# A change to a kernel

A Trainium2 kernel in raw Bass. Each change is traced through the code before it is run; then its result is given, and at the end why.

## The inputs

From the reference program:

~~~python
kernel_name = 'mk_conv_attn_hybrid_d2_conv_nchw512_r2_d289b2'
~~~

The reference program's inputs, by name, type and shape:

~~~text
x: float32 [8, 256, 32, 32]
L0_conv_norm_w: float32 [256]
L0_conv_norm_b: float32 [256]
L0_conv_qkv_w: float32 [768, 256]
L0_conv_qkv_b: float32 [768]
L0_conv_proj_w: float32 [256, 256]
L0_conv_proj_b: float32 [256]
L1_attn_W_K: float32 [256, 256]
L1_attn_b_K: float32 [256]
L1_attn_W_Q: float32 [256, 256]
L1_attn_b_Q: float32 [256]
L1_attn_W_V: float32 [256, 256]
L1_attn_b_V: float32 [256]
L1_attn_W_O: float32 [256, 256]
L1_attn_b_O: float32 [256]
L1_ffn_expert_sel: float32 [32, 256]
L1_ffn_keys: float32 [32, 256, 64]
L1_ffn_values: float32 [32, 64, 256]
~~~

## The kernel

This version passes the check below. Parts that the changes do not touch are left out, as marked.

~~~python
from contextlib import ExitStack
import numpy as np
import concourse.bass as bass
from concourse import mybir
ACT = mybir.ActivationFunctionType
ALU = mybir.AluOpType
AX_X = mybir.AxisListType.X
F32 = mybir.dt.float32
F32R = mybir.dt.float32r
BF16 = mybir.dt.bfloat16
P = 128
HALF = 512
HEADS_PER_GROUP = 4
MASKED = -1.0e30
def spread(main, side):
    out, done = [], 0
    for n, step in enumerate(main):
        out.append(step)
        upto = len(side) * (n + 1) // len(main)
        out += side[done:upto]
        done = upto
    return out
def rows_later(steps, by=2):
    out, held = [], []
    for s in steps:
        if s[0] == "row":
            held.append([s, by])
            continue
        out.append(s)
        for h in held:
            h[1] -= 1
        out += [h[0] for h in held if h[1] == 0]
        held = [h for h in held if h[1] > 0]
    return out + [h[0] for h in held]
class Steps:
    def __init__(self, tiles, halves, channel_tiles, expert_tiles):
        self.tiles, self.halves, self.groups, self.experts = tiles, halves, channel_tiles, expert_tiles
    def qk(self, st, g, halves=None):
        out = []
        for hf in range(self.halves) if halves is None else halves:
            out += [("qk", st, g, "q", hf), ("qk", st, g, "k", hf), ("stack", st, g, hf)]
        return out
    def v(self, st):
        return [("v", st, n) for n in range(self.tiles // 2)]
    def top(self, st, g, hf):
        per_half = self.tiles // self.halves
        out = []
        for j in range(HEADS_PER_GROUP):
            out += [("top", st, g, j, i) for i in range(per_half * hf, per_half * (hf + 1))] + [("row", st, g, j, hf)]
        return out
    def mix(self, st, g, hf, wide):
        last = self.tiles // self.halves * (hf + 1) if st else self.tiles
        return [("mix", st, g, hf, k, wide) for k in range(last)]
    def out(self, st, hf):
        return [("out", st, hf, ct) for ct in range(self.groups)]
    def first(self):
        return [("stats",), ("gn",), ("split", 0), ("split", 1)] + self.qk(0, 0) + self.v(0)[:2]
    def experts_of(self, tops):
        ups = [("up", hf, j) for hf in range(self.halves) for j in range(self.experts)]
        steps = spread(ups, tops) if tops else ups
        at = steps.index(("up", 0, self.experts - 1)) + 1
        behind = at + 2 if tops else at
        return steps[:at] + [("lower", 0)] + steps[at:behind] + [("down", 0)] + steps[behind:] + [("lower", 1)]
    def batch(self, experts):
        tops = rows_later(self.top(0, 0, 0) + self.top(0, 0, 1) + self.top(0, 1, 0) + self.top(0, 1, 1))
        if experts:
            steps = self.qk(0, 1, [0]) + [("logits",)] + self.v(0)[2:] + self.qk(0, 1, [1]) + [("inputs",)]
            steps += tops[:3] + [("turn",)] + tops[3:10] + self.experts_of(tops[10:])
        else:
            steps = self.v(0)[2:] + self.qk(0, 1) + tops
        a, b, c, d = (self.mix(0, g, hf, True) for hf in (0, 1) for g in (0, 1))
        steps += a[:1] + ([("down", 1)] if experts else []) + a[1:] + b[:1] + [("norm", 0, 0, 0), b[1], ("div", 0, 0, 0), b[2], ("fin", 0, 0, 0)] + b[3:]
        steps += c[:1] + [("norm", 0, 1, 0), c[1], ("div", 0, 1, 0), c[2], ("fin", 0, 1, 0), c[3]] + self.out(0, 0)
        steps += [c[4], ("lna", 0, 0), c[5], ("lnb", 0, 0), c[6], c[7], ("parts", 0)]
        steps += d[:1] + [("norm", 0, 0, 1), d[1]] + self.qk(1, 0, [0]) + [("div", 0, 0, 1), d[2], ("fin", 0, 0, 1)]
        t = rows_later(self.top(1, 0, 0))
        steps += d[3:5] + spread(d[5:8] + self.v(1)[:2], t)
        e, f, g, h = (self.mix(1, g, hf, hf == g) for hf in (0, 1) for g in (0, 1))
        t = rows_later(self.top(1, 1, 0))
        steps += e[:1] + [("norm", 0, 1, 1)] + self.qk(1, 1, [0]) + [("div", 0, 1, 1), e[1], e[2], ("fin", 0, 1, 1)]
        steps += [e[3]] + t[:3] + self.out(0, 1) + t[3:8] + [("lna", 0, 1)] + t[8:]
        steps += f[:1] + [("norm", 1, 0, 0), ("lnb", 0, 1), f[1], f[2], ("parts", 1), ("div", 1, 0, 0)]
        steps += self.qk(1, 0, [1]) + [("fin", 1, 0, 0)] + self.v(1)[2:]
        steps += spread([f[3]] + self.qk(1, 1, [1]), rows_later(self.top(1, 0, 1)))
        m = [g[1], ("div", 1, 1, 0), g[2], ("fin", 1, 1, 0)] + g[3:]
        t = rows_later(self.top(1, 1, 1))
        steps += g[:1] + [("norm", 1, 1, 0)] + spread(m[:-1], t[:-1]) + [m[-1], t[-1]]
        steps += h[:1] + [("norm", 1, 0, 1), h[1], ("div", 1, 0, 1), h[2], ("fin", 1, 0, 1), ("stats",), h[3]]
        steps += self.out(1, 0) + [("gn",), h[4], ("lna", 1, 0), h[5], ("split", 0), ("lnb", 1, 0), h[6], h[7]]
        steps += [("norm", 1, 1, 1), ("div", 1, 1, 1)] + self.qk(0, 0, [0]) + [("fin", 1, 1, 1)] + self.v(0)[:2]
        steps += self.out(1, 1)
        steps += [("split", 1), ("lna", 1, 1)] + self.qk(0, 0, [1]) + [("lnb", 1, 1)]
        return steps
    def last(self):
        return [("logits",), ("inputs",), ("turn",)] + self.experts_of([]) + [("down", 1)]
LINKS = {"stats": 3, "gn": 8, "div": 2, "lna": 1, "lnb": 5, "logits": 5}
N_CONSTS = 15
def events(steps):
    kinds = {}
    def add(kind, key):
        kinds.setdefault(kind, {})[key] = len(kinds.get(kind, {})) + 1
    turn = {"one": 0, "two": 0}
    def use(bank, key):
        add(f"{bank}{turn[bank] % 2}", key)
        turn[bank] += 1
    for s in steps:
        kind = s[0]
        add(kind, s)
        if kind in ("gn", "qk", "v", "out", "lna", "lnb", "logits", "turn", "up"):
            use("one", s)
        if kind == "mix":
            for n in range(2 if s[5] else HEADS_PER_GROUP):
                use("two" if s[5] else "one", s + (n,))
        if kind in ("top", "row"):
            use("two", s)
        if kind in ("norm", "down"):
            add("acc", s)
        if kind in ("split", "parts", "inputs"):
            add("acts", s)
        if kind == "stack":
            add(f"stacks{s[2]}{s[3]}", s[:3])
        for n in range(LINKS.get(kind, 0)):
            add("link", s + (n,))
    return kinds
def kernel_body(nc: bass.Bass, x, mats, vecs, norm_wb, sel_t, experts, out, w_dram):
    B, C, T = x.shape
    E = sel_t.shape[2]
    H = experts.shape[0] * P // E
    CT = C // P
    NH = T // HALF
    TT = T // P
    PH = HALF // P
    G = HEADS_PER_GROUP
    HD = P // G
    MID = 3 * HD
    ET = E * H // P
    EPT = P // H
    RING = 4
    SCALE = float(HD) ** -0.5
    NORM_GROUP = C // 32
    STACK = 16 * 3
    assert NH == 2 and ET * NH % RING == 0 and 4 * C == T
    plan = Steps(TT, NH, CT, ET)
    SECTIONS = {"first": plan.first(), "head": plan.batch(False), "body": plan.batch(True), "last": plan.last()}
    EVENTS = {name: events(steps) for name, steps in SECTIONS.items()}
    BEFORE = {"first": [], "head": ["first"], "body": ["first", "head"], "last": ["first", "head"]}
    class Section:
        def __init__(self, name, it=None):
            self.name, self.it = name, it
            self.steps, self.no = SECTIONS[name], EVENTS[name]
        def total(self, name, kind):
            return len(EVENTS[name].get(kind, {}))
        def value(self, kind, n, each=1):
            n += sum(self.total(b, kind) for b in BEFORE[self.name])
            if self.name == "body":
                return ((self.it - 1) * self.total("body", kind) + n) * each
            if self.name == "last":
                return ((B - 1) * self.total("body", kind) + n) * each
            return n * each
        def any(self, kind, n):
            value = n + sum(self.total(b, kind) for b in BEFORE[self.name])
            return value + ((B - 1) * self.total("body", kind) if self.name == "last" else 0) > 0
        def bank(self, u):
            return next((b, self.no[b][u]) for b in ("one0", "one1", "two0", "two1") if u in self.no.get(b, {}))
    def cols(st, i):
        return P * (i + 1) if st else T
    def first(st, hf, k):
        return max(0, P * (k - PH * hf)) if st else 0
    def last_tile(st, hf):
        return (PH * (hf + 1) if st else TT) - 1
    def last_mix(sec, s):
        _, st, g, hf = s
        return next(m for m in sec.no["mix"] if m[1:5] == (st, g, hf, last_tile(st, hf)))
    def half(hf):
        return slice(HALF * hf, HALF * hf + HALF)
    with ExitStack() as ctx:
        def sb(name, shape, dt=F32):
            return ctx.enter_context(nc.sbuf_tensor(name, shape, dt))
        def sem(name):
            return ctx.enter_context(nc.semaphore(name))
        w_hi = sb("w_hi", [P, 8, CT, C], F32R)
        w_lo = sb("w_lo", [P, 8, CT, C], F32R)
        bias = sb("bias", [P, 8, CT])
        gnw = sb("gnw", [P, 2, CT])
        sel_w = sb("sel_w", [P, CT, E])
# ... lines 186 to 191 left out
        block_w = sb("block_w", [P, P])
        ones32 = sb("ones32", [P, HD])
        x_in = sb("x_in", [P, CT, T])
        x_res = sb("x_res", [P, CT, T])
        xt = sb("xt", [P, CT, HALF])
        xn = sb("xn", [P, CT, T])
        act_hi = sb("act_hi", [P, CT, T], F32R)
# ... lines 199 to 201 left out
        q_st, k_st = stacks[:, 0, :, :, :], stacks[:, 1, :, :, :]
        v_sb = sb("v_sb", [P, TT, C])
        probs = sb("probs", [P, 2, G, HALF])
        squares = sb("squares", [P, CT, HALF])
        tops = sb("tops", [P, G, TT], BF16)
        rsum = sb("rsum", [P, HALF])
        o_sb = sb("o_sb", [P, HALF])
        var_sb = sb("var_sb", [P, HALF])
        rstd = sb("rstd", [P, HALF])
        st6 = sb("st6", [P, CT, NH, 6])
        mv = sb("mv", [P, CT, 2])
        small = sb("small", [P, 8, CT, 2])
        expert_sb = sb("expert_sb", [P, RING, CT * P + C])
        pad_sel = sb("pad_sel", [P, TT, E + 8])
        top8 = sb("top8", [P, TT, 8])
        w_turn = sb("w_turn", [P, NH, P])
        rtmp = squares[:, 0, :]
        w_tok = squares[:, 0, 0:TT * E].rearrange("p (i e) -> p i e", e=E)
        rest = squares[:, 1, 0:TT * (E + 8)].rearrange("p (i e) -> p i e", e=E + 8)
        gated = probs[:, 0, :, :]
        keys_parts = nat[:, 0, :].rearrange("p (r c) -> p r c", r=4)
        vals_parts = nat[:, 1, :].rearrange("p (r c) -> p r c", r=4)
        gated_hi = nat[:, 2, :].rearrange("p (r t) -> p r t", r=2)
        gated_lo = nat[:, 3, :].rearrange("p (r t) -> p r t", r=2)
        gate_bc = probs[:, 1, :, :]
        ps_two = ctx.enter_context(nc.psum_tensor("ps_two", [P, 2, T], F32))
        ps_one = ctx.enter_context(nc.psum_tensor("ps_one", [P, 2, HALF], F32))
        ps_acc = ctx.enter_context(nc.psum_tensor("ps_acc", [P, 2, HALF], F32))
        passed = sem("passed")
        passed_too = sem("passed_too")
        consts = sem("consts")
        fills = sem("fills")
        weights_in = sem("weights_in")
        weights_hi = sem("weights_hi")
        weights_lo = sem("weights_lo")
        x_loaded = sem("x_loaded")
        bank_full = {b: sem(f"{b}_full") for b in ("one0", "one1", "two0", "two1")}
        bank_read = {b: sem(f"{b}_read") for b in ("one0", "one1", "two0", "two1")}
# ... lines 240 to 245 left out
        xt_ready = sem("xt_ready")
        logged = sem("logged")
        inverse = sem("inverse")
        ln_root = sem("ln_root")
        xn_ready = sem("xn_ready")
        acts_hi = sem("acts_hi")
        acts_lo = sem("acts_lo")
        nat_hi_ready = sem("nat_hi_ready")
        stacked = [[[sem(f"stacked{g}_{hf}_{j}") for j in range(G)] for hf in range(NH)] for g in range(CT)]
        v_ready = sem("v_ready")
        row_ready = sem("row_ready")
        mixed = sem("mixed")
        acc_read = sem("acc_read")
        out_read = sem("out_read")
        att_ready = sem("att_ready")
        att_hi = sem("att_hi")
        att_lo = sem("att_lo")
        squared = sem("squared")
        gates = sem("gates")
        gates_out = sem("gates_out")
        gate_in = [sem(f"gate_in{n}") for n in range(RING)]
        expert_in = [sem(f"expert_in{n}") for n in range(RING)]
        keys_up = sem("keys_up")
        keys_down = sem("keys_down")
        vals_up = sem("vals_up")
# ... lines 271 to 275 left out
        def f(ap):
            return ap.bitcast(F32)
        def run(eng, emit):
            emit(Section("first"), None)
            emit(Section("head"), 0)
            with eng.Fori(1, B) as it:
                emit(Section("body", it), it)
            emit(Section("last"), B)
        block = ctx.enter_context(nc.Block())
        @block.sync
        def _(sp):
            sp.dma_start(x_in[:, :, :], x[0].rearrange("(k p) t -> p k t", p=P)).then_inc(x_loaded, 16)
            sp.dma_start(probs[:, :, :, :].rearrange("p a g t -> p (a g t)"),
                         mats.rearrange("p m k c -> p (m k c)")).then_inc(weights_in, 16)
            sp.dma_start(bias[:, :, :], vecs).then_inc(weights_in, 16)
            sp.dma_start(gnw[:, :, :], norm_wb).then_inc(weights_in, 16)
            sp.dma_start(sel_w[:, :, :], sel_t).then_inc(weights_in, 16)
            def emit(sec, it):
                def hold(semaphore, kind, n, each=1):
                    sp.wait_ge(semaphore, sec.value(kind, n, each))
                    sp.sem_inc(passed, 1)
                def read(u):
                    b, n = sec.bank(u)
                    hold(bank_read[b], b, n)
# ... lines 300 to 332 left out
            last = Section("last")
            sp.wait_ge(gates_out, last.value("turn", 1, 16 * TT))
            for hf in range(NH):
                sp.wait_ge(stored[hf], last.value("turn", 1, 16))
        @block.gpsimd
        def _(pool):
# ... lines 339 to 344 left out
            pool.memset(mean_w[:], 1.0 / C).then_inc(consts, 1)
            pool.memset(ones32[:], 1.0).then_inc(consts, 1)
            pool.wait_ge(consts, 8)
            for m, value in ((ident, 1.0), (ident_bf, 1.0), (minus_bf, -1.0)):
# ... lines 349 to 362 left out
            def emit(sec, it):
                def hold(semaphore, kind, n, each=1):
                    pool.wait_ge(semaphore, sec.value(kind, n, each))
                    pool.sem_inc(passed_too, 1)
                def load_expert(m):
                    pool.dma_start(expert_sb[:, m % RING, :], experts[m % ET]).then_inc(expert_in[m % RING], 16)
                def load_gates(m):
                    hf, j = divmod(m, ET)
                    row = w_dram[EPT * j:EPT * j + EPT, half(hf)]
                    pool.dma_start(gate_bc[:, m % RING, :],
                                   bass.AP(row.tensor, row.offset, [[T, EPT], [0, H], [1, HALF]])
                                   ).then_inc(gate_in[m % RING], 16)
                def lower(m, upper_parts, parts, c, lowered):
                    pool.wait_ge(upper_parts, sec.value("up", m + 1))
                    pool.tensor_tensor(parts[:, 2 + m % 2, :], expert_sb[:, m % RING, c:c + C],
                                       f(parts[:, m % 2, :]), ALU.subtract).then_inc(lowered, 1)
# ... lines 379 to 407 left out
        def _(pe):
            def split(acc, lhs, rhs, start, stop):
                (lh, ll), (rh, rl) = lhs, rhs
                pe.matmul(acc, lh, rh, start=start, stop=False)
                pe.matmul(acc, lh, rl, start=False, stop=False)
                return pe.matmul(acc, ll, rh, start=False, stop=stop)
            def parts(m, k, lo, hi):
                return w_hi[:, m, k, lo:hi], w_lo[:, m, k, lo:hi]
            def expert(both, m, n):
                return both[:, m % 2, P * n:P * n + P], both[:, 2 + m % 2, P * n:P * n + P]
            def acts(k, lo, hi):
                return act_hi[:, k, lo:hi], act_lo[:, k, lo:hi]
            def emit(sec, it):
                def bank(u):
                    b, n = sec.bank(u)
                    if sec.any(b, n - 1):
                        pe.wait_ge(bank_read[b], sec.value(b, n - 1))
                    return (ps_one if b[:3] == "one" else ps_two)[:, int(b[3]), :]
                def filled(mm, u):
                    mm.then_inc(bank_full[sec.bank(u)[0]], 1)
                def read(u):
                    b, n = sec.bank(u)
                    pe.wait_ge(bank_read[b], sec.value(b, n))
                def maxima(s):
                    _, st, g, j, hf = s
                    u = ("top", st, g, j, PH * hf + PH - 1)
                    others = [("top", st, g, j, i) for i in range(PH * hf, PH * hf + PH - 1)]
                    others = [o for o in others if sec.bank(o)[0] != sec.bank(u)[0]]
                    return others[-1:] + [u]
                def times_values(s):
                    _, st, g, hf, k, wide = s
                    a = first(st, hf, k)
                    n = 2 if wide else G
                    read(s + (n - 2,))
                    read(s + (n - 1,))
                    if k == 0:
                        if g == 0:
                            pe.wait_ge(v_ready, sec.value("v", sec.no["v"][("v", st, (last_tile(st, hf) - 1) // 2)]))
                        if sec.any("acc", sec.no["acc"][("norm", st, g, hf)] - 1):
                            pe.wait_ge(acc_read, sec.value("acc", sec.no["acc"][("norm", st, g, hf)] - 1))
                        if sec.any("norm", sec.no["norm"][("norm", st, g, hf)] - 1):
                            pe.wait_ge(out_read, sec.value("norm", sec.no["norm"][("norm", st, g, hf)] - 1))
                    for j in range(G):
                        c = P * g + HD * j
                        pe.matmul(ps_acc[HD * j:HD * j + HD, 0, a:HALF], v_sb[:, k, c:c + HD],
                                  probs[:, sec.no["mix"][s] % 2, j, a:HALF],
                                  start=(k == 0), stop=(k == last_tile(st, hf)))
                def sums(s):
                    _, st, g, hf, k, _ = s
                    a = first(st, hf, k)
                    for j in range(G):
                        mm = pe.matmul(ps_acc[HD * j:HD * j + HD, 1, a:HALF], ones32[:],
                                       probs[:, sec.no["mix"][s] % 2, j, a:HALF],
                                       start=(k == 0), stop=(k == last_tile(st, hf)))
                    mm.then_inc(mixed, 1)
                def times_down(hf, j):
                    m = hf * ET + j
                    pe.wait_ge(gated_down, sec.value("up", m + 1))
                    pe.wait_ge(vals_down, sec.value("up", m + 1))
                    if j == 0:
                        pe.wait_ge(acc_read, sec.value("acc", sec.no["acc"][("down", hf)] - 1))
                    for ct in range(CT):
                        mm = split(ps_acc[:, ct, :], expert(vals_parts, m, ct), (gated_hi[:, m % 2, :], gated_lo[:, m % 2, :]),
                                   j == 0, j == ET - 1)
                    mm.then_inc(downed, 1)
                for s in sec.steps:
                    kind = s[0]
                    if kind == "gn":
                        pe.wait_ge(gn_stats, sec.value("gn", sec.no["gn"][s]))
                        filled(pe.matmul(bank(s)[:, 0:2 * CT], block_w[:],
                                         small[:, 0, :, :].rearrange("p k s -> p (k s)"),
                                         start=True, stop=True), s)
                    elif kind == "qk":
                        _, st, g, w, hf = s
                        key = ("parts", hf) if st else ("split", hf)
                        if g == 0:
                            pe.wait_ge(acts_lo, sec.value("acts", sec.no["acts"][key]))
                        acc = bank(s)
                        m = 4 * st + "qk".index(w)
                        for k in range(CT):
                            mm = split(acc, parts(m, k, P * g, P * g + P),
                                       acts(k, HALF * hf, HALF * hf + HALF), k == 0, k == CT - 1)
                        filled(mm, s)
                    elif kind == "v":
                        _, st, n = s
# ... lines 493 to 499 left out
                    elif kind == "top":
# ... lines 501 to 507 left out
                        for c0 in range(0, n_keys, HALF):
# ... lines 509 to 512 left out
                            if diag:
                                mm = pe.matmul(acc[:, c1 - P:c1], ident_bf[:], mask_qk[:], start=False, stop=True)
                        filled(mm, s)
                    elif kind == "row":
                        _, st, g, j, hf = s
                        for u in maxima(s):
                            if sec.bank(u)[0] != sec.bank(s)[0]:
                                read(u)
                        acc = bank(s)
                        for i in range(PH * hf, PH * hf + PH):
                            mm = pe.matmul(acc[MID:MID + 1, P * i:P * i + P], tops[:, j, i:i + 1], minus_bf[:],
                                           start=True, stop=True)
                        filled(mm, s)
                    elif kind == "mix":
                        _, st, g, hf, k, wide = s
                        if k == 0:
                            pe.wait_ge(row_ready, sec.value("row", sec.no["row"][("row", st, g, G - 1, hf)]))
                        a = first(st, hf, k)
                        diag = st == 1 and k >= PH * hf
                        per = 2 if wide else 1
                        for n in range(G // per):
                            if n == G // per // 2 and k > 0:
                                times_values(("mix", st, g, hf, k - 1, wide))
                            u = s + (n,)
                            acc = bank(u)
                            for j in range(per * n, per * n + per):
                                at = acc[:, HALF * (j % per):HALF * (j % per) + HALF]
                                mm = pe.matmul(at[:, a:HALF], k_st[0:MID + 1, g, j, P * k:P * k + P],
                                               q_st[0:MID + 1, g, j, HALF * hf + a:HALF * hf + HALF],
                                               start=True, stop=not diag)
                                if diag:
                                    mm = pe.matmul(at[:, a:a + P], ident_bf[:], mask_kq[:], start=False, stop=True)
                            filled(mm, u)
                        if k > 0:
                            sums(("mix", st, g, hf, k - 1, wide))
                    elif kind == "norm":
                        _, st, g, hf = s
                        times_values(last_mix(sec, s))
                        sums(last_mix(sec, s))
                    elif kind == "out":
                        _, st, hf, ct = s
                        pe.wait_ge(att_lo, sec.value("fin", sec.no["fin"][("fin", st, CT - 1, hf)]))
                        acc = bank(s)
                        for k in range(CT):
                            mm = split(acc, parts(4 * st + 3, k, P * ct, P * ct + P),
                                       acts(k, HALF * hf, HALF * hf + HALF), k == 0, k == CT - 1)
                        filled(mm, s)
                    elif kind == "lna":
                        _, ln, hf = s
                        for ct in range(CT):
                            read(("out", ln, hf, ct))
                        acc = bank(s)
                        for k in range(CT):
                            mm = pe.matmul(acc, mean_w[:], x_res[:, k, half(hf)], start=(k == 0), stop=(k == CT - 1))
                        filled(mm, s)
                    elif kind == "lnb":
                        pe.wait_ge(squared, sec.value("lnb", sec.no["lnb"][s]))
                        acc = bank(s)
                        for k in range(CT):
                            mm = pe.matmul(acc, mean_w[:], squares[:, k, :], start=(k == 0), stop=(k == CT - 1))
                        filled(mm, s)
                    elif kind == "logits":
                        pe.wait_ge(xn_ready, sec.value("lnb", 0))
# ... lines 576 to 610 left out
        def _(act):
            act.preload_act_table_set("natural_log_exp_and_others")
            staged = probs[:, :, :, :].rearrange("p a g t -> p (a g t)")
            act.wait_ge(weights_in, 64)
            act.copy(w_hi[:, :, :, :].rearrange("p m k c -> p (m k c)"), staged).then_inc(weights_hi, 1)
            act.wait_ge(weights_lo, 1)
            def emit(sec, it):
                def full(u):
                    b, n = sec.bank(u)
                    act.wait_ge(bank_full[b], sec.value(b, n))
                    return (ps_one if b[:3] == "one" else ps_two)[:, int(b[3]), :]
                def read(u):
                    b, n = sec.bank(u)
                    act.wait_ge(bank_read[b], sec.value(b, n))
                def done(ins, u):
                    ins.then_inc(bank_read[sec.bank(u)[0]], 1)
                def logarithms():
                    return sec.value("gn", gn_seen) + sec.value("lnb", lnb_seen) + sec.value("div", div_seen)
                def inverse_root(out_, var, ready):
                    act.activation(out_, var, ACT.Ln).then_inc(logged, 1)
                    act.wait_ge(logged, logarithms())
                    act.activation(out_, out_, ACT.Exp, scale=-0.5).then_inc(ready, 1)
                def upper_keys(m):
                    r = m % RING
                    act.wait_ge(expert_in[r], (sec.value("turn", 0) * (NH * ET // RING) + m // RING + 1) * 16)
                    act.copy(keys_parts[:, m % 2, :], expert_sb[:, r, 0:C]).then_inc(keys_up, 1)
                gn_seen = lnb_seen = div_seen = 0
                for s in sec.steps:
                    kind = s[0]
                    if kind == "gn":
                        gn_seen += 1
                        act.wait_ge(gn_var, sec.value("gn", gn_seen))
                        inverse_root(small[:, 5, :, 0], small[:, 4, :, 0], gn_root)
                    elif kind == "split":
                        hf = s[1]
                        act.wait_ge(xt_ready, sec.value("split", sec.no["split"][s]))
                        if sec.name != "first":
                            read(("out", 1, hf, CT - 1))
                        act.copy(act_hi[:, :, half(hf)], xt[:, :, :]).then_inc(acts_hi, 1)
                    elif kind == "qk":
                        _, st, g, w, hf = s
                        acc = full(s)
                        if w == "q":
                            other = 1 - g
                            n = {(0, 0): 2, (0, 1): 0, (1, 0): 1, (1, 1): 1}[(st, g)] if sec.name != "first" else 0
                            for j in range(G):
                                if sec.any(f"stacks{other}{hf}", n):
                                    act.wait_ge(stacked[other][hf][j], sec.value(f"stacks{other}{hf}", n, STACK))
                        m = 4 * st + "qk".index(w)
                        act.activation(nat[:, 2 * "qk".index(w), half(hf)], acc, ACT.Identity,
                                       bias=bias[:, m, g:g + 1]).then_inc(nat_hi_ready, 1)
                    elif kind == "v":
                        _, st, n = s
                        done(act.copy(v_sb[:, 2 * n:2 * n + 2, :].rearrange("p i c -> p (i c)"), full(s)), s)
                        b, number = sec.bank(s)
                        act.wait_ge(bank_read[b], sec.value(b, number))
# ... lines 667 to 669 left out
                        b, n = sec.bank(s)
                        full(s)
                        done(act.copy(q_st[MID:MID + 1, g, j, half(hf)],
                                      ps_two[MID:MID + 1, int(b[3]), half(hf)]), s)
                        act.wait_ge(bank_read[b], sec.value(b, n))
                        act.sem_inc(row_ready, 1)
                    elif kind == "mix":
                        _, st, g, hf, k, wide = s
                        a = first(st, hf, k)
                        n = sec.no["mix"][s]
                        if sec.any("mix", n - 2):
                            act.wait_ge(mixed, sec.value("mix", n - 2))
                        if n <= 2 and sec.name == "body":
                            act.wait_ge(acc_read, sec.value("acc", sec.no["acc"][("down", NH - 1)]))
                        per = 2 if wide else 1
                        for i in range(G // per):
                            acc = full(s + (i,)).rearrange("p (g t) -> p g t", g=per)
                            done(act.activation(probs[:, n % 2, per * i:per * i + per, a:HALF], acc[:, :, a:HALF],
                                                ACT.Exp, scale=SCALE), s + (i,))
                    elif kind == "norm":
                        _, st, g, hf = s
                        act.wait_ge(mixed, sec.value("mix", sec.no["mix"][last_mix(sec, s)]))
                        if sec.any("norm", sec.no["norm"][s] - 1):
                            act.wait_ge(att_ready, sec.value("div", sec.no["norm"][s] - 1))
                        act.copy(o_sb[:], ps_acc[:, 0, :]).then_inc(out_read, 1)
                    elif kind == "div":
                        _, st, g, hf = s
                        if sec.any("lnb", lnb_seen):
                            act.wait_ge(xn_ready, sec.value("lnb", lnb_seen))
                        div_seen += 1
                        act.wait_ge(acc_read, sec.value("acc", sec.no["acc"][("norm",) + s[1:]]))
                        act.activation(rstd[:], rsum[:], ACT.Ln).then_inc(logged, 1)
                        act.wait_ge(logged, logarithms())
                        act.activation(rstd[:], rstd[:], ACT.Exp, scale=-1.0).then_inc(inverse, 1)
                    elif kind == "fin":
                        _, st, g, hf = s
                        act.wait_ge(att_ready, sec.value("div", sec.no["norm"][("norm",) + s[1:]]))
                        act.activation(act_hi[:, g, half(hf)], rsum[:], ACT.Identity,
                                       bias=bias[:, 4 * st + 2, g:g + 1]).then_inc(att_hi, 1)
                    elif kind == "lna":
                        _, ln, hf = s
                        read(s)
                        n = lnb_seen
                        if sec.any("lnb", n):
                            act.wait_ge(squared_read, sec.value("lnb", n))
                        act.activation(squares[:, :, :], xn[:, :, half(hf)], ACT.Square).then_inc(squared, 1)
                    elif kind == "lnb":
# ... lines 717 to 719 left out
                        if sec.any("lnb", lnb_seen - 1):
                            act.wait_ge(xn_ready, sec.value("lnb", lnb_seen - 1))
                        act.wait_ge(att_ready, sec.value("div", div_seen))
                        inverse_root(rstd[:], var_sb[:], ln_root)
                    elif kind == "parts":
# ... lines 725 to 739 left out
                    elif kind == "up":
# ... lines 741 to 747 left out
                        act.copy(gated_hi[:, m % 2, :], gated[:, m % RING, :]).then_inc(gated_up, 1)
                        act.copy(vals_parts[:, m % 2, :], expert_sb[:, m % RING, C:2 * C]).then_inc(vals_up, 1)
                    elif kind == "logits":
                        done(act.activation(w_tok, full(s)[:, 0:TT * E].rearrange("p (i e) -> p i e", e=E),
# ... lines 752 to 754 left out
        def _(dve):
# ... lines 756 to 766 left out
            def emit(sec, it):
                def full(u):
                    b, n = sec.bank(u)
                    dve.wait_ge(bank_full[b], sec.value(b, n))
                    return (ps_one if b[:3] == "one" else ps_two)[:, int(b[3]), :]
                def read(u):
                    b, n = sec.bank(u)
                    dve.wait_ge(bank_read[b], sec.value(b, n))
                def done(ins, u):
                    ins.then_inc(bank_read[sec.bank(u)[0]], 1)
                def lower(m):
                    dve.wait_ge(gated_up, sec.value("up", m + 1))
                    dve.tensor_tensor(gated_lo[:, m % 2, :], gated[:, m % RING, :], f(gated_hi[:, m % 2, :]), ALU.subtract).then_inc(gated_down, 1)
                links = [0]
                def link(ins):
                    links[0] += 1
                    ins.then_inc(linked, 1)
                    dve.wait_ge(linked, sec.value("link", links[0]))
                def refine(y, var, tmp):
                    link(dve.tensor_tensor(tmp, var, y, ALU.mult))
                    link(dve.tensor_tensor(tmp, tmp, y, ALU.mult))
                    link(dve.tensor_scalar(tmp, tmp, -0.5, 1.5, ALU.mult, ALU.add))
                    link(dve.tensor_tensor(y, y, tmp, ALU.mult))
                for s in sec.steps:
                    kind = s[0]
                    if kind == "stats":
# ... lines 793 to 803 left out
                        dve.tensor_tensor(small[:, 0, :, 1], small[:, 1, :, 0], mv[:, :, 1],
                                          ALU.add).then_inc(gn_stats, 1)
                    elif kind == "gn":
                        n = sec.no["gn"][s]
# ... lines 808 to 813 left out
                        dve.tensor_scalar(small[:, 4, :, 0], small[:, 3, :, 1], 1e-5, None,
                                          ALU.add).then_inc(gn_var, 1)
                        dve.wait_ge(gn_root, sec.value("gn", n))
                        refine(small[:, 5, :, 0], small[:, 4, :, 0], small[:, 5, :, 1])
# ... lines 818 to 825 left out
                    elif kind == "split":
                        hf = s[1]
                        n = sec.no["split"][s]
                        if sec.any("acts", sec.no["acts"][s] - 1):
                            dve.wait_ge(acts_lo, sec.value("acts", sec.no["acts"][s] - 1))
                        for k in range(CT):
                            ins = dve.tensor_scalar(xt[:, k, :], x_in[:, k, half(hf)], small[:, 6, k, 0:1],
                                                    small[:, 7, k, 0:1], ALU.mult, ALU.add)
                        ins.then_inc(xt_ready, 1)
                        dve.wait_ge(xt_ready, sec.value("split", n))
# ... lines 836 to 838 left out
                    elif kind == "qk":
                        _, st, g, w, hf = s
                        m, n = 4 * st + "qk".index(w), 2 * "qk".index(w)
                        acc = full(s)
                        dve.wait_ge(nat_hi_ready, sec.value("qk", sec.no["qk"][s]))
                        done(dve.scalar_tensor_tensor(out=nat[:, n + 1, half(hf)], in0=acc, scalar=bias[:, m, g:g + 1],
                                                      in1=f(nat[:, n, half(hf)]), op0=ALU.add,
                                                      op1=ALU.subtract), s)
                    elif kind == "top":
                        _, st, g, j, i = s
                        acc = full(s)
                        if i % PH == 0:
                            if sec.any("row", sec.no["row"][("row", st, g, j, i // PH)] - G):
                                dve.wait_ge(row_ready, sec.value("row", sec.no["row"][("row", st, g, j, i // PH)] - G))
                        done(dve.reduce_max(tops[:, j, i:i + 1], acc[:, 0:cols(st, i)], AX_X), s)
                    elif kind == "norm":
                        _, st, g, hf = s
                        dve.wait_ge(mixed, sec.value("mix", sec.no["mix"][last_mix(sec, s)]))
                        if sec.any("fin", sec.no["norm"][s] - 1):
                            dve.wait_ge(att_lo, sec.value("fin", sec.no["norm"][s] - 1))
                        dve.tensor_copy(rsum[:], ps_acc[:, 1, :]).then_inc(acc_read, 1)
                    elif kind == "div":
                        _, st, g, hf = s
                        dve.wait_ge(inverse, sec.value("div", sec.no["div"][s]))
                        link(dve.tensor_tensor(rsum[:], rsum[:], rstd[:], ALU.mult))
                        link(dve.scalar_tensor_tensor(out=rsum[:], in0=rsum[:], scalar=-2.0, in1=rstd[:],
                                                      op0=ALU.add, op1=ALU.mult))
                        dve.wait_ge(out_read, sec.value("div", sec.no["div"][s]))
                        dve.scalar_tensor_tensor(out=rsum[:], in0=o_sb[:], scalar=-1.0, in1=rsum[:],
                                                 op0=ALU.mult, op1=ALU.mult).then_inc(att_ready, 1)
                    elif kind == "fin":
                        _, st, g, hf = s
                        n = sec.no["fin"][s]
                        dve.wait_ge(att_ready, sec.value("div", n))
                        dve.wait_ge(att_hi, sec.value("fin", n))
                        dve.scalar_tensor_tensor(out=act_lo[:, g, half(hf)], in0=rsum[:],
                                                 scalar=bias[:, 4 * st + 2, g:g + 1],
                                                 in1=f(act_hi[:, g, half(hf)]),
                                                 op0=ALU.add, op1=ALU.subtract).then_inc(att_lo, 1)
                    elif kind == "out":
                        _, st, hf, ct = s
                        acc = full(s)
                        before = x_res if st else x_in
                        if st == 0 and sec.name == "body":
                            dve.wait_ge(stored[hf], sec.value("turn", 1, 16))
                        done(dve.scalar_tensor_tensor(out=x_res[:, ct, half(hf)], in0=acc,
                                                      scalar=bias[:, 4 * st + 3, ct:ct + 1],
                                                      in1=before[:, ct, half(hf)], op0=ALU.add, op1=ALU.add), s)
                    elif kind == "lna":
                        _, ln, hf = s
# ... lines 889 to 942 left out
                    elif kind == "down":
# ... lines 944 to 946 left out
                        dve.tensor_tensor(x_res[:, 1, half(hf)], ps_acc[:, 1, :], x_res[:, 1, half(hf)],
                                          ALU.add).then_inc(acc_read, 1)
                assert links[0] == len(sec.no.get("link", {})), (sec.name, links[0])
            run(dve, emit)
def next_batch(it, batches):
    return it + 1 if isinstance(it, int) else (it + 1) % batches
def kernel(**inputs):
# ... lines 954 to 957 left out
    T = Hh * Ww
    CT = C // P
# ... lines 960 to 968 left out
    E, _, H = keys.shape
    ET = E * H // P
    def by_partition(m):
        return np.moveaxis(m.reshape(m.shape[:-1] + (CT, P)), -1, 0)
# ... lines 973 to 984 left out
    args = [nc.dram_tensor(n, v.shape, mybir.dt.from_np(v.dtype), kind="ExternalInput").ap()
            for n, v in arrays.items()]
    out = nc.dram_tensor("out_dram", (B, C, T), F32, kind="ExternalOutput").ap()
    w_dram = nc.dram_tensor("gates_dram", (E, T), F32, kind="Internal").ap()
# ... lines 989 to 992 left out
~~~

## The check

Each version is built for the chip and then run in the instruction-level simulator with its race detector on. The run must end, and the outputs must be finite and agree with the reference within bounds. A version can fail by a data race, a semaphore race, a deadlock, NaN or inf, wrong values, a read of memory that it has not written, or a refusal by the build. The simulator fills memory that was never written with NaN and refuses most reads of bytes that still belong to an earlier tile.

## Change 1, to the kernel above

~~~diff
--- before.py
+++ after.py
@@ -95,6 +95,8 @@
         return [("logits",), ("inputs",), ("turn",)] + self.experts_of([]) + [("down", 1)]
 LINKS = {"stats": 3, "gn": 8, "div": 2, "lna": 1, "lnb": 5, "logits": 5}
 N_CONSTS = 15
+def added_up(s):
+    return s[1] == 0 and s[4] < 7
 def events(steps):
     kinds = {}
     def add(kind, key):
@@ -115,6 +117,8 @@
             use("two", s)
         if kind in ("norm", "down"):
             add("acc", s)
+        if kind == "mix" and added_up(s):
+            add("add", s)
         if kind in ("split", "parts", "inputs"):
             add("acts", s)
         if kind == "stack":
@@ -168,9 +172,11 @@
         return max(0, P * (k - PH * hf)) if st else 0
     def last_tile(st, hf):
         return (PH * (hf + 1) if st else TT) - 1
+    def mix_at(sec, st, g, hf, k):
+        return next(m for m in sec.no["mix"] if m[1:5] == (st, g, hf, k))
     def last_mix(sec, s):
         _, st, g, hf = s
-        return next(m for m in sec.no["mix"] if m[1:5] == (st, g, hf, last_tile(st, hf)))
+        return mix_at(sec, st, g, hf, last_tile(st, hf))
     def half(hf):
         return slice(HALF * hf, HALF * hf + HALF)
     with ExitStack() as ctx:
@@ -224,6 +230,7 @@
         gated_hi = nat[:, 2, :].rearrange("p (r t) -> p r t", r=2)
         gated_lo = nat[:, 3, :].rearrange("p (r t) -> p r t", r=2)
         gate_bc = probs[:, 1, :, :]
+        psums = expert_sb[:, :, :]
         ps_two = ctx.enter_context(nc.psum_tensor("ps_two", [P, 2, T], F32))
         ps_one = ctx.enter_context(nc.psum_tensor("ps_one", [P, 2, HALF], F32))
         ps_acc = ctx.enter_context(nc.psum_tensor("ps_acc", [P, 2, HALF], F32))
@@ -255,6 +262,7 @@
         v_ready = sem("v_ready")
         row_ready = sem("row_ready")
         mixed = sem("mixed")
+        added = sem("added")
         acc_read = sem("acc_read")
         out_read = sem("out_read")
         att_ready = sem("att_ready")
@@ -449,16 +457,24 @@
                             pe.wait_ge(out_read, sec.value("norm", sec.no["norm"][("norm", st, g, hf)] - 1))
                     for j in range(G):
                         c = P * g + HD * j
-                        pe.matmul(ps_acc[HD * j:HD * j + HD, 0, a:HALF], v_sb[:, k, c:c + HD],
-                                  probs[:, sec.no["mix"][s] % 2, j, a:HALF],
-                                  start=(k == 0), stop=(k == last_tile(st, hf)))
+                        mm = pe.matmul(ps_acc[HD * j:HD * j + HD, 0, a:HALF], v_sb[:, k, c:c + HD],
+                                       probs[:, sec.no["mix"][s] % 2, j, a:HALF],
+                                       start=(k == 0), stop=(k == last_tile(st, hf)))
+                    if added_up(s):
+                        mm.then_inc(mixed, 1)
                 def sums(s):
                     _, st, g, hf, k, _ = s
                     a = first(st, hf, k)
+                    last = k == last_tile(st, hf)
                     for j in range(G):
                         mm = pe.matmul(ps_acc[HD * j:HD * j + HD, 1, a:HALF], ones32[:],
                                        probs[:, sec.no["mix"][s] % 2, j, a:HALF],
-                                       start=(k == 0), stop=(k == last_tile(st, hf)))
+                                       start=(k == 0 or st == 0), stop=last and st == 1)
+                    if st == 0:
+                        pe.wait_ge(added, sec.value("add", sec.no["add"][mix_at(sec, st, g, hf, k - 1)]))
+                        for j in range(G):
+                            mm = pe.matmul(ps_acc[HD * j:HD * j + HD, 1, :], ones32[:], psums[:, j, :],
+                                           start=False, stop=True)
                     mm.then_inc(mixed, 1)
                 def times_down(hf, j):
                     m = hf * ET + j
@@ -543,7 +559,7 @@
                                 if diag:
                                     mm = pe.matmul(at[:, a:a + P], ident_bf[:], mask_kq[:], start=False, stop=True)
                             filled(mm, u)
-                        if k > 0:
+                        if k > 0 and not added_up(("mix", st, g, hf, k - 1, wide)):
                             sums(("mix", st, g, hf, k - 1, wide))
                     elif kind == "norm":
                         _, st, g, hf = s
@@ -679,6 +695,8 @@
                         n = sec.no["mix"][s]
                         if sec.any("mix", n - 2):
                             act.wait_ge(mixed, sec.value("mix", n - 2))
+                        if st == 0 and sec.any("add", sec.no["add"].get(s, sec.no["add"][mix_at(sec, 0, g, hf, 6)] + 1) - 2):
+                            act.wait_ge(added, sec.value("add", sec.no["add"].get(s, sec.no["add"][mix_at(sec, 0, g, hf, 6)] + 1) - 2))
                         if n <= 2 and sec.name == "body":
                             act.wait_ge(acc_read, sec.value("acc", sec.no["acc"][("down", NH - 1)]))
                         per = 2 if wide else 1
@@ -851,6 +869,18 @@
                             if sec.any("row", sec.no["row"][("row", st, g, j, i // PH)] - G):
                                 dve.wait_ge(row_ready, sec.value("row", sec.no["row"][("row", st, g, j, i // PH)] - G))
                         done(dve.reduce_max(tops[:, j, i:i + 1], acc[:, 0:cols(st, i)], AX_X), s)
+                    elif kind == "mix" and added_up(s):
+                        _, st, g, hf, k, wide = s
+                        n = sec.no["add"][s]
+                        for u in range(2 if wide else G):
+                            read(s + (u,))
+                        if k == 0:
+                            if sec.any("mix", sec.no["mix"][s] - 1):
+                                dve.wait_ge(mixed, sec.value("mix", sec.no["mix"][s] - 1))
+                            dve.tensor_copy(psums, probs[:, sec.no["mix"][s] % 2, :, :]).then_inc(added, 1)
+                        else:
+                            dve.wait_ge(added, sec.value("add", n - 1))
+                            dve.tensor_tensor(psums, psums, probs[:, sec.no["mix"][s] % 2, :, :], ALU.add).then_inc(added, 1)
                     elif kind == "norm":
                         _, st, g, hf = s
                         dve.wait_ge(mixed, sec.value("mix", sec.no["mix"][last_mix(sec, s)]))
~~~

### Trace

1. Hunks in order.
 - `added_up` marks mixes with st 0 and k < 7. `events` numbers them under "add".
 - `mix_at` looks a mix up by (st, g, hf, k). `last_mix` now calls it.
 - `psums = expert_sb[:, :, :]` is a new name for the expert ring.
 - `added` is a new semaphore.
 - PE `times_values` increments `mixed` for added-up mixes. `sums` for st 0 uses `start=True`, then waits `added` and adds four matmuls over `psums`.
 - PE mix skips `sums` for added-up k.
 - ACT mix gets a wait on `added` for st 0.
 - DVE gets a mix branch that copies or adds `probs` into `psums`.

2. Shapes. NH is 2, so T = 1024. From `4 * C == T`, C = 256 and CT = 2. `expert_sb` is [P, 4, 2*128 + 256] = [P, 4, 512], and `probs[:, b, :, :]` is [P, 4, 512]. The copy and the add match, and both are fp32 in SBUF on the Vector engine, which is legal. `psums[:, j, :]` is [P, 512] fp32 moving against `ones32[:]` fp32, giving 32 output partitions by 512 columns, one bank. No space is added.

3. Does the PSUM accumulation stay sound? For st 0, `sums` runs only for k = 7, from "norm". Each j writes its own quadrant of bank 1 with `start=True`, then adds `psums` with `start=False`. The Trainium skill's PSUM page says the clear covers the bank on the written quadrants only, so j = 1 does not clear j = 0. The result is probs(k=7) plus the sum of k = 0..6. Bank 1's previous reader is guarded by the `acc_read` wait at k == 0. That closes.

4. Does `mixed` still count one per mix? For k = 0..6 of st 0 `times_values` increments and `sums` is skipped. For k = 7 `added_up` is false and `sums` increments. For st 1 only `sums` increments. One each, in the same order.

5. `psums` reuse between groups. DVE at k = 0 of b waits `mixed` for mix number n-1, which is a[7]. That increment sits on the last `psums` matmul of `sums`, after `added` for a[6]. The overwrite of a's sums is therefore ordered behind PE's reads. At k > 0, `added` n-1 orders the DVE read after write. Closed by `sec.no["mix"][s] - 1`.

6. Is `probs` safe from being overwritten before DVE has read it? Mix n uses buffer n % 2, so ACT at mix n must wait for the readers of mix n-2. PE's read is covered by `mixed` n-2. DVE's read needs the right `added` value. In head:
 - a[0..7] are mixes 1..8, and a[0..6] are adds 1..7. b[0] is mix 9 and add 8.
 - a[2]: mix 3, reuses mix 1 (a[0], add 1). It waits 3 - 2 = 1. Correct.
 - a[5]: mix 6, reuses a[3], add 4. It waits 4. Correct.
 - a[7]: no own add, so `mix_at(..., 6)` gives 7, plus 1 is 8, minus 2 is 6. Its buffer is a[5], add 6. Correct.
 - b[0]: mix 9, buffer 1, last used by mix 7 = a[6], which is add 7. It waits 8 - 2 = 6. One short.
 - b[1]: mix 10, buffer 0, last used by a[7], which has no add. It waits 9 - 2 = 7, harmless.

 So b[0]'s exponentials are not made to wait for DVE's add of a[6].

7. Does anything else order that pair? DVE's a[6] step is `dve.tensor_tensor(psums, psums, probs[:, 1, :, :], ALU.add)`, increment number 7 of `added`. ACT at b[0] waits:
 - `mixed` at 7, which is PE's `times_values` for a[6]. That waits on `bank_read` (ACT's own increments) and, at k = 0, on `v_ready` and accumulator waits; none involves add 7.
 - `added` at 6.
 - `bank_full` for b[0]. PE issues b[0]'s logits before ("norm", 0, 0, 0), and PE's only wait on add 7 is inside `sums`, called from that later norm.
 - PE's `row_ready` wait at b[0] concerns rows of g = 1, hf = 0, all listed before a[0] in head, before DVE's a[6] step.
 - ACT's a[7], between them, waits `mixed` 6 and `added` 6.

 Nothing reaches add 7. The write by ACT of `probs[:, 1, ...]` for b[0] and the DVE read for a[6] are unordered.

8. Could timing hide it? The add covers 2048 fp32 elements at 1x on the Vector engine, about 2048 / 0.96, or 2.1 µs plus overhead. It can begin only after add 6, the same event that releases ACT's a[7], whose two 1024-element activations take about 2 µs. The b[0] write starts close to the end of the add, so overlap is plausible; a detector of missing order needs no overlap. The same shortfall recurs wherever one st 0 group directly follows another.

9. Stage 1 after d: e[0] is mix 33 and reuses d[6]'s buffer with no `added` wait, since the guard is `st == 0`. The tops and rows spread behind d[5:8] pass through DVE, and PE's `row_ready` wait at e[0] follows them, so order exists there by DVE program order.

10. In body the steps are a[:1], then ("down", 1), then a[1:]. DVE now has an instruction at a[0] that waits `read(s + (u,))`, ACT's exponentials of a[0]. ACT at n = 1 in body runs `act.wait_ge(acc_read, ... ("down", NH - 1))`. That `acc_read` comes from DVE's "down" branch, in `for s in sec.steps` order after a[0]. The bank number names exactly a[0]'s use, so no earlier increment meets it. DVE waits for ACT and ACT waits for DVE: a deadlock in the first body trip, if B is above 1.

11. Is `expert_sb` free when DVE writes it? The Pool lines that issue `load_expert` are partly left out, so no claim is made on prefetch against `psums`.

12. Weighing. Two faults stand. The unordered `probs` access lies in head, which runs before the loop and has no "down" step to block it. The deadlock lies in body, later. A detector that reports at the access meets the head race first; if it reports only at the end, the hang would be seen instead. The forecast is a data race on `probs` between DVE's add of a[6] and ACT's exponentials of b[0], with the hang as the nearest alternative.

Verdict before the run: it fails with a data race (chance of passing: 2 in 100).

### Result

The version failed with a data race.

~~~text
RaceCondition: Single-core race (core 0)
WRITE(probs) without proper synchronization with prior op READ(probs) which is DVE instruction #108, but this WRITE is only synchronized with DVE instructions through #107.
Prior Instruction I-9771 : DVE TensorTensor wait:S[added]>=6 out=[dt.float32@expert_sb_set:[[2048, 128], [1, 2048]]] in=[dt.float32@expert_sb_set:[[2048, 128], [1, 2048]], dt.float32@probs_set+2048:[[4096, 128], [1, 2048]]] op=AluOpType.add  update:S[added]++1
Current Instruction I-7042 : ACT Activation wait:S[two0_full]>=49 out=[dt.float32@probs_set+2048:[[4096, 128], [1, 1024]]] in=[dt.float32@ps_two_set:[[2048, 128], [1, 1024]], 0, 0.1767766952966369, 0] func=ActivationFunctionType.Exp  update:S[two0_read]++1
~~~

## Trying a fix

Trace step 6 found this: the unsynchronized `probs` READ is DVE #108, a[6]'s add, whose own `added` wait is 6; the ACT WRITE is b[0]'s Exp. Deriving the wait from mix n - 2 also covers e[0]. Steps 10 and 11 are mended with it.

~~~diff
--- before.py
+++ after.py
@@ -70,5 +70,5 @@
             steps = self.v(0)[2:] + self.qk(0, 1) + tops
         a, b, c, d = (self.mix(0, g, hf, True) for hf in (0, 1) for g in (0, 1))
-        steps += a[:1] + ([("down", 1)] if experts else []) + a[1:] + b[:1] + [("norm", 0, 0, 0), b[1], ("div", 0, 0, 0), b[2], ("fin", 0, 0, 0)] + b[3:]
+        steps += ([("down", 1)] if experts else []) + a + b[:1] + [("norm", 0, 0, 0), b[1], ("div", 0, 0, 0), b[2], ("fin", 0, 0, 0)] + b[3:]
         steps += c[:1] + [("norm", 0, 1, 0), c[1], ("div", 0, 1, 0), c[2], ("fin", 0, 1, 0), c[3]] + self.out(0, 0)
         steps += [c[4], ("lna", 0, 0), c[5], ("lnb", 0, 0), c[6], c[7], ("parts", 0)]
@@ -374,4 +374,5 @@
                     pool.sem_inc(passed_too, 1)
                 def load_expert(m):
+                    hold(mixed, "mix", 0)
                     pool.dma_start(expert_sb[:, m % RING, :], experts[m % ET]).then_inc(expert_in[m % RING], 16)
                 def load_gates(m):
@@ -696,6 +697,7 @@
                         if sec.any("mix", n - 2):
                             act.wait_ge(mixed, sec.value("mix", n - 2))
-                        if st == 0 and sec.any("add", sec.no["add"].get(s, sec.no["add"][mix_at(sec, 0, g, hf, 6)] + 1) - 2):
-                            act.wait_ge(added, sec.value("add", sec.no["add"].get(s, sec.no["add"][mix_at(sec, 0, g, hf, 6)] + 1) - 2))
+                        before = list(sec.no["mix"])[n - 3] if n > 2 else None
+                        if before in sec.no["add"]:
+                            act.wait_ge(added, sec.value("add", sec.no["add"][before]))
                         if n <= 2 and sec.name == "body":
                             act.wait_ge(acc_read, sec.value("acc", sec.no["acc"][("down", NH - 1)]))
~~~

b[0] now waits for add 7, and every group boundary follows the same rule. With ("down", 1) before a[0], DVE reaches the `acc_read` increment that ACT needs. `load_expert` waits for the earlier sections' mixes, so its loads follow the `psums` reads of those mixes. A load placed by a left-out Pool line during a batch's mixes would still race; that is the main risk. Chance of passing: 77 in 100.

The patched version passed the check.

The run confirms that the patched version passes; it was not run on a chip. The `before` lookup cures the reported race. No run tested the step move or the `load_expert` hold alone. The hold guesses at left-out Pool lines and waits for every earlier section's mixes, though `psums` is last read in ("norm", 0, 1, 1). PE's first logits of a[0] no longer precede ("down", 1).

## Why change 1 failed

The code sets the rule: a two-slot buffer needs the last reader of mix n - 2. Add numbers fall behind mix numbers because each st 0 group has eight mixes and seven adds. Before the change only PE read these `probs`, so `mixed` at n - 2 was enough.

A chip has the same hole: the Trainium skill's architecture page says engines are independent and unsynchronised access is a real hazard, so a late DVE add could sum b[0]'s values.

The trace in hindsight. Steps 6 and 7 decided it: the wait fell one add short at the group boundary, and nothing else ordered the pair. The message confirms the buffer and the pair; the value that ACT waits for comes from the code, as the message does not print that wait.

Step 8's timing is an estimate that the finding did not need. Step 11 rested on left-out Pool lines. The pass does not settle whether the failing version lacked order on `expert_sb`, since the patched version adds a wait there.

Step 10's deadlock was not reached, since the race in head came first. By the code it holds if `B` is above 1: in the body, DVE at a[0] waits for ACT's exponentials, while ACT waits for the later `("down", 1)`. The patched version does not have it, because `("down", 1)` now precedes a[0].

To carry over. When a new engine reads a two-slot buffer but skips some uses, derive the writer's wait from the reader's count at the use two back, and recount it at each group boundary. Also check that a new instruction does not sit ahead of an older one that its producer waits for.
